# A change to a kernel

A Trainium2 kernel in raw Bass. Each change is traced through the code before it is run; then its result is given, and at the end why.

## The inputs

From the reference program:

~~~python
kernel_name = 'mk_flamingo_gated_d2_seqx_r4_f7f0a2'
~~~

The reference program's inputs, by name, type and shape:

~~~text
x: float32 [8, 256, 256]
ctx_1024: float32 [8, 120, 256]
mask_Bx1x1xS2_ff0: float32 [8, 1, 1, 120]
g_xattn: float32 [2]
g_ffn: float32 [2]
L0_xattn_Wq: float32 [256, 256]
L0_xattn_bq: float32 [256]
L0_xattn_Wk: float32 [256, 256]
L0_xattn_bk: float32 [256]
L0_xattn_Wv: float32 [256, 256]
L0_xattn_bv: float32 [256]
L0_xattn_Wo: float32 [256, 256]
L0_xattn_bo: float32 [256]
L0_ffn_router_w: float32 [256, 8]
L0_ffn_w_gate: float32 [8, 256, 688]
L0_ffn_w_up: float32 [8, 256, 688]
L0_ffn_w_down: float32 [8, 688, 256]
L1_xattn_Wq: float32 [256, 256]
L1_xattn_bq: float32 [256]
L1_xattn_Wk: float32 [256, 256]
L1_xattn_bk: float32 [256]
L1_xattn_Wv: float32 [256, 256]
L1_xattn_bv: float32 [256]
L1_xattn_Wo: float32 [256, 256]
L1_xattn_bo: float32 [256]
L1_ffn_router_w: float32 [8, 256]
L1_ffn_w1_all: float32 [8, 256, 256]
L1_ffn_w2_all: float32 [8, 256, 256]
~~~

## The kernel

This version passes the check below. Parts that the changes do not touch are left out, as marked.

~~~python
from contextlib import ExitStack
import concourse.bass as bass
from concourse import mybir
F32 = mybir.dt.float32
BF16 = mybir.dt.bfloat16
I32 = mybir.dt.int32
U32 = mybir.dt.uint32
ALU = mybir.AluOpType
ACT = mybir.ActivationFunctionType
X = mybir.AxisListType.X
P = 128
NEG = -1000000000.0
def need(eng, sem, value):
    if not isinstance(value, int) or value > 0:
        eng.wait_ge(sem, value)
def apart(eng, passed, *waits):
    for sem, v in waits:
        need(eng, sem, v)
    if any(not isinstance(v, int) for _, v in waits):
        eng.sem_inc(passed, 1)
def flamingo_kernel(nc, x, ctx_rows, mask, g_xattn, g_ffn, attn_w, attn_b, router_w, experts, out):
    NB, S, D = x.shape
    K = ctx_rows.shape[1]
    H = 16
    DH = D // H
    HP = P // DH
    KT = D // P
    NT = NB * S // P
    QT = S // P
    NU = NT
    Q4 = 32
    NE = router_w[0].shape[1]
# ... lines 33 to 44 left out
    with es:
        def sb(name, shape, dt=F32):
            return es.enter_context(nc.sbuf_tensor(name, shape, dt))
        def sem(name):
            return es.enter_context(nc.semaphore(name))
# ... lines 50 to 52 left out
        wr = sb("wr", [P, 2, KT, NE])
# ... lines 54 to 64 left out
        kT_all = w_all[:, kv_at:kv_at + NB * KT * K].rearrange("p (b m k) -> p b m k", b=NB, m=KT)
        v_early = sb("v_early", [P, 2, HP, 3, DH])
        v_late = w_all[:, kv_at + NB * KT * K:kv_at + NB * KT * K + (NB - 2) * HP * 3 * DH].rearrange(
# ... lines 68 to 71 left out
        ctxT = w_all[:, (NE - 2) * EW[0]:(NE - 2) * EW[0] + KT * NB * K].rearrange("p (k b n) -> p k b n", k=KT, b=NB)
        m4 = sb("m4", [P, P])
        cT = sb("cT", [P, 2, KT, P])
# ... lines 75 to 81 stand in the diff
        xn1T = share[:, 2560:3072].rearrange("p (k s) -> p k s", k=KT)
        xg = share[:, 0:768].rearrange("p (u d) -> p u d", u=U3)
        xgT = share[:, 768:1024].rearrange("p (k n) -> p k n", k=KT)
        act_sb = share[:, 1024:1712]
        h_sb = share[:, 1712:2400]
        hT = share[:, 2400:3168].rearrange("p (c n) -> p c n", c=6)
        y_sb = share[:, 3168:3936].rearrange("p (u d) -> p u d", u=U3)
        zrow = y_sb[:, 1, :]
# ... lines 90 to 95 stand in the diff
        rstd1 = sb("rstd1", [P, 2, QT])
        nm1 = sb("nm1", [P, 2, QT])
        st2 = sb("st2", [P, QT, 6])
# ... lines 99 to 102 left out
        jc, be, sbx = (share[:, 2048 + n * MAX_BLOCKS:2048 + (n + 1) * MAX_BLOCKS] for n in range(3))
        cmpb = share[:, 2400:2400 + MAX_BLOCKS * NE]
        logits = share[:, 3840:3856].rearrange("p (t e) -> p t e", t=2)
        topnow = share[:, 3856:3872].rearrange("p (t e) -> p t e", t=2)
        idx8 = share[:, 3872:3888].bitcast(U32).rearrange("p (t e) -> p t e", t=2)
        rk = share[:, 3888:3904].rearrange("p (t e) -> p t e", t=2)
# ... lines 109 to 112 left out
        maskb = sb("maskb", [P, 2, NE], BF16)
        cumb = sb("cumb", [P, NE], BF16)
# ... lines 115 to 127 left out
        wcomb = sb("wcomb", [P, NT, TOPK])
        ident = sb("ident", [P, P])
        hmask = sb("hmask", [P, HP])
# ... lines 131 to 137 stand in the diff
        eR = sb("eR", [P, NE])
        thr = sb("thr", [P, NT])
        jrow = sb("jrow", [P, MAX_BLOCKS])
        lower = sb("lower", [P, NE, NE])
        mhalf = sb("mhalf", [P, QT])
        ps = es.enter_context(nc.psum_tensor("ps", [P, 8, 512], F32))
# ... lines 144 to 161 left out
        C_g = sem("consts_pool")
# ... lines 163 to 166 left out
        C_bo = sem("output_bias_ready")
        C_e = sem("head_parity_ready")
        C_qs = sem("query_scale_ready")
# ... lines 170 to 187 stand in the diff
        a_xn1, a_xn2 = (sem(n) for n in ("xn1_ready", "xn2_ready"))
        d_r1, d_mask, d_rk, d_slot, d_cum = (sem(n) for n in ("route_step", "mask_ready", "rank_read", "slots_ready", "cum_ready"))
        d_r2 = sem("route2_step")
# ... lines 191 to 199 left out
        e_x, e_act, e_hT, e_hTv, e_y, e_h = (sem(n) for n in ("blkT_ready", "act_ready", "hT_ready_a", "hT_ready_v", "y_ready", "h_ready"))
        g_z = sem("zeros_ready")
        g_bias = sem("bias_added")
# ... lines 203 to 209 stand in the diff
        def at(u):
            return u // 2, u % 2 == 0, u // 2 + 1 < NB
        def run_blocks(eng, l, step):
# ... lines 213 to 236 left out
        def _(sp):
# ... lines 238 to 253 left out
            sp.dma_start(bv[:, :], v_b.unsqueeze(0).to_broadcast([P, D])).then_inc(L_vr, 16)
# ... lines 255 to 257 left out
            sp.dma_start(bo[:, :], o_b.unsqueeze(0).to_broadcast([P, D])).then_inc(L_gates, 16)
            sp.dma_start(wr[:, 0, :, :], router_w[0].rearrange("(k p) n -> p k n", p=P)).then_inc(L_vr, 16)
# ... lines 260 to 264 left out
            sp.dma_start(wr[:, 1, :, :], router_w[1].rearrange("(k p) n -> p k n", p=P)).then_inc(L_small1, 16)
            for l in range(2):
                for e in range(NE):
                    sp.wait_ge(p_o, NU * l + min(1 + 2 * e, NU - 2))
# ... lines 269 to 271 left out
                    if l == 0 and e == NE - 1:
                        sp.wait_ge(p_pv[1], NU)
# ... lines 274 to 293 left out
                if l == 0:
# ... lines 295 to 300 left out
                    sp.dma_start(bv[:, :], v_b.unsqueeze(0).to_broadcast([P, D])).then_inc(L_b1, 16)
                    sp.dma_start(bo[:, :], o_b.unsqueeze(0).to_broadcast([P, D])).then_inc(L_b1, 16)
# ... lines 303 to 315 left out
        def _(g):
            g.memset(ident[:], 0.0).then_inc(C_id, 1)
            g.memset(hmask[:], 1.0).then_inc(C_g, 1)
            g.memset(mhalf[:], -0.5).then_inc(C_g, 1)
            g.memset(sel[:], 0.0).then_inc(C_g, 1)
# ... lines 321 to 323 left out
            g.wait_ge(C_g, 3)
            g.affine_select(out=hmask[:], in_=hmask[:], compare_op=ALU.is_ge, fill=0.0, base=0,
                            pattern=[[-DH, HP]], channel_multiplier=1).then_inc(C_g, 1)
            g.affine_select(out=sel[:], in_=sel[:], compare_op=ALU.not_equal, fill=-1.0, base=0,
                            pattern=[[-1, 4], [0, K]], channel_multiplier=1).then_inc(C_g, 1)
            g.wait_ge(C_g, 5)
            g.affine_select(out=hmask[:], in_=hmask[:], compare_op=ALU.is_ge, fill=0.0, base=DH - 1,
                            pattern=[[DH, HP]], channel_multiplier=-1).then_inc(C_g, 1)
            for n in range(1, 4):
                g.affine_select(out=sel[:], in_=sel[:], compare_op=ALU.not_equal, fill=-1.0, base=-Q4 * n,
                                pattern=[[-1, 4], [0, K]], channel_multiplier=1).then_inc(C_g, 1)
# ... lines 335 to 353 stand in the diff
                                pattern=[[1, NE], [-1, NE]], channel_multiplier=0).then_inc(C_g, 1)
                ramp(iota8[:], NE, 1, 0, 0).then_inc(C_g, 1)
                ramp(eR[:], NE, REGION, 0, 0).then_inc(C_g, 1)
                ramp(thr[:], NT, P, 0, 0).then_inc(C_g, 1)
                ramp(jrow[:], MAX_BLOCKS, 1, 0, 0).then_inc(C_g, 1)
            def rstd(mv, ve, out_, nm, ready, s_ve, s_pw, v_, s_out):
                g.tensor_scalar(nm, mv[0], -1.0, None, ALU.mult).then_inc(s_ve, 1)
# ... lines 361 to 364 left out
                g.tensor_tensor(nm, nm, out_, ALU.mult).then_inc(s_out, 1)
# ... lines 366 to 377 left out
            def add_bias(B):
# ... lines 379 to 382 left out
                g.tensor_tensor(xb, xb, bo[:, :].unsqueeze(1).to_broadcast([P, QT, D]), ALU.add).then_inc(g_bias, 1)
# ... lines 384 to 389 left out
            def scatter(B):
                l, b = B // NB, B % NB
                g.wait_ge(d_slot, B + 1)
                for t in range(2):
                    for k in range(TOPK):
                        g.indirect_dma_start(xs_dram, bass.IndirectOffsetOnAxis(ap=slot_now[:, t, k:k + 1], axis=0),
                                             xn2[:, (NU * l + 2 * b + t) % 6, :], None).then_inc(D_sc, 16)
            for l in range(2):
                if l == 1:
                    for u in range(U3):
                        g.wait_ge(D_y[u], 16 * MAX_BLOCKS // U3)
                    g.wait_ge(d_yi, 1)
                    gather(0, 0)
                    gather(0, 1)
# ... lines 404 to 410 stand in the diff
                    late_consts()
                add_bias(NB * l)
                add_bias(NB * l + 1)
                for u in range(NU):
                    b, even, nxt = at(u)
                    B, G = NB * l + b, NU * l + u
                    if even:
# ... lines 418 to 438 left out
        def _(a):
# ... lines 440 to 442 left out
            a.dma_start(gates[:, 0:2], g_xattn.unsqueeze(0).to_broadcast([P, 2])).then_inc(L_gates, 16)
            a.dma_start(gates[:, 2:4], g_ffn.unsqueeze(0).to_broadcast([P, 2])).then_inc(L_gates, 16)
            a.wait_ge(C_mf, 1)
            for g in range(4):
                a.dma_start(mask_f[Q4 * g:Q4 * g + 3, :, :], mask.unsqueeze(0).to_broadcast([3, NB, K])).then_inc(L_mask, 16)
            a.dma_start(mask_col[0:K, :], mask.rearrange("b k -> k b"), allow_slow_non_contiguous=True).then_inc(L_mcol, 16)
            for l in range(2):
                def ctx_evac(h):
                    for k in range(KT):
                        a.wait_ge(p_ctx, 4 * l + 2 * h + k + 1)
                        a.copy(ctxT[:, k, 4 * h:4 * h + 4, :].rearrange("p b n -> p (b n)"),
                               ps[:, BANK_C[h][k], 0:4 * K]).then_inc(a_ctx, 1)
                def k_evac(h, m):
                    a.wait_ge(p_k, 4 * l + 2 * h + m + 1)
                    a.activation(kT_all[:, 4 * h:4 * h + 4, m, :], ps[:, BANK_K[l][h][m], 0:4 * K].rearrange("p (b n) -> p b n", b=4),
                                 ACT.Identity, bias=bk[:, l, m:m + 1]).then_inc(a_k, 1)
                def ln1_apply(B):
                    b, f = B % NB, B % 2
                    a.wait_ge(g_rs1, B + 1)
                    need(a, p_xnT, B)
                    for t in range(2):
                        i = a.activation(xn1[:, t, :], x_sb[:, 2 * b + t, :], ACT.Identity, bias=nm1[:, f, t:t + 1],
                                         scale=rstd1[:, f, t:t + 1])
                    i.then_inc(a_xn1, 1)
                def xnT_evac(B, bank):
                    a.wait_ge(p_xnT, B + 1)
                    need(a, p_q, 2 * B)
                    a.copy(xn1T[:, :, :], ps[:, bank, :].rearrange("p (k n) -> p k n", k=KT)).then_inc(a_xnT, 1)
                def q_evac(B, banks):
                    need(a, p_e, 2 * B - 2)
                    a.wait_ge(C_q, l + 1)
                    for m in range(KT):
                        a.wait_ge(p_q, 2 * B + m + 1)
                        for e in range(2):
# ... lines 477 to 486 stand in the diff
                    src = ps[0:K, 4 + 2 * h:6 + 2 * h, :]
                    dst = probs[0:K, h, :, :, :].rearrange("p g j q -> p g (j q)")
                    b = G % NU // 2
                    if l == 0:
                        a.activation(dst, src, ACT.Exp, bias=mask_col[0:K, b:b + 1]).then_inc(a_e[h], 1)
                    else:
                        a.activation(dst, src, ACT.Exp).then_inc(a_e[h], 1)
                def ln2_apply(G):
                    qt = G % 2
                    a.wait_ge(g_rs2, G + 1)
                    need(a, p_x2, G - 5)
                    need(a, D_sc, 64 * (G // 2 - 2))
                    a.activation(xn2[:, G % 6, :], x_sb[:, G % NU, :], ACT.Identity, bias=nm2[:, qt:qt + 1],
                                 scale=rstd2[:, qt:qt + 1]).then_inc(a_xn2, 1)
# ... lines 501 to 511 stand in the diff
                    ln1_apply(B0)
                    ctx_evac(0)
                    k_evac(0, 0)
                    k_evac(0, 1)
                    xnT_evac(B0, 2)
                    a.wait_ge(L_gates, 48)
                    a.activation(tg[:, :], gates[:, :], ACT.Tanh).then_inc(C_a, 1)
                    q_evac(B0, (3, 1))
                    ln1_apply(B0 + 1)
                    xnT_evac(B0 + 1, 6)
                    ctx_evac(1)
                else:
                    ctx_evac(0)
                    ctx_evac(1)
                    for h in range(2):
                        for m in range(KT):
                            k_evac(h, m)
                    ln1_apply(B0)
                    xnT_evac(B0, 2)
# ... lines 531 to 567 stand in the diff
                    J = MAX_BLOCKS * l + j
                    nq = len(UP[l]) // 2 or 1
                    if l == 0:
                        for q in range(2):
                            a.wait_ge(b_up, 4 * j + 2 * q + 1)
                            need(a, e_h, 2 * j - 1 + q)
# ... lines 574 to 581 left out
                    a.copy(hT[:, 0:n, :], ps[:, 4, 0:n * P].rearrange("p (c n) -> p c n", c=n)).then_inc(e_hT, 1)
                run_blocks(a, l, blk)
        @block.vector
        def _(v):
            v.memset(mask_f, 0.0).then_inc(C_mf, 1)
            v.memset(cumb[:], 0.0)
            def first_consts():
                v.wait_ge(C_g, 9)
# ... lines 590 to 593 left out
                v.tensor_scalar(qs[:, :], emask[:, :], 0.25, None, ALU.mult).then_inc(C_qs, 1)
                v.wait_ge(C_qs, 1)
            def query_bias(l):
                v.wait_ge(*((L_qk, 32) if l == 0 else (L_small1, 48)))
                v.tensor_tensor(bq4[:, l, :, :], bq[:, l, :].unsqueeze(2).to_broadcast([P, KT, 2]),
                                qs[:, :].unsqueeze(1).to_broadcast([P, KT, 2]), ALU.mult).then_inc(C_q, 1)
            def split_mask():
                v.wait_ge(L_mask, 64)
                v.wait_ge(C_e, 3)
                v.tensor_scalar(mask_f, mask_f, mk[:, 0:1], -NEG, ALU.mult, ALU.mult).then_inc(d_m, 1)
                v.wait_ge(d_m, 1)
                for part in range(1, 3):
                    v.tensor_copy(mask_hi, mask_f).then_inc(d_m, 1)
                    v.wait_ge(d_m, 2 * part)
                    v.scalar_tensor_tensor(out=mask_f, in0=mask_hi, scalar=mk[:, 1:2] if part == 1 else sel[:, 2, 0:1], in1=mask_f,
                                           op0=ALU.mult, op1=ALU.add).then_inc(d_m, 1)
                    v.wait_ge(d_m, 2 * part + 1)
                v.tensor_copy(mask3[:, :, :], mask_f).then_inc(d_m, 1)
            for l in range(2):
# ... lines 613 to 623 left out
                def combine(L, b):
                    v.wait_ge(D_gl[b], 64 * (L + 1))
                    for k in range(TOPK):
                        for t in range(2):
# ... lines 628 to 630 left out
                            v.scalar_tensor_tensor(out=xt, in0=yg[:, b, t, k, :], scalar=wcomb[:, 2 * b + t, k:k + 1],
                                                   in1=xt, op0=ALU.mult, op1=ALU.add).then_inc(d_comb if k else d_c1, 1)
                def values(B, bank):
                    b = B % NB
                    v.wait_ge(p_v, B + 1)
                    v.wait_ge(*((L_vr, 16) if l == 0 else (L_b1, 32)))
                    v.tensor_tensor(value_rows(b)[:, :, 0:3:2, :], ps[0:K, bank, 0:D].rearrange("p (g s d) -> p g s d", s=2, d=DH),
# ... lines 638 to 653 stand in the diff
                    v.wait_ge(g_bias, G // 2 + 1)
                    xt = x_sb[:, G % NU, :]
                    v.scalar_tensor_tensor(out=xt, in0=ps[:, 1, 0:D], scalar=tg[:, l:l + 1], in1=xt,
                                           op0=ALU.mult, op1=ALU.add).then_inc(d_o, 1)
                    v.wait_ge(d_o, G + 1)
                    v.bn_stats(st2[:, qt, :], xt).then_inc(d_st2, 1)
# ... lines 660 to 668 stand in the diff
                        v.wait_ge(d_r1, 7 * B + t + 1)
                        v.max_index(idx8[:, t, :], topnow[:, t, :], logits[:, t, :]).then_inc(d_r1, 1)
                    v.tensor_copy(top8[:, 2 * b:2 * b + 2, :], topnow[:, :, :]).then_inc(d_r1, 1)
                    v.wait_ge(d_r1, 7 * B + 5)
                    v.tensor_copy(idxf[:, :, :], idx8[:, :, 0:TOPK]).then_inc(d_r1, 1)
                    v.wait_ge(d_r1, 7 * B + 6)
                    oh = onehot[:, 2 * b:2 * b + 2, :, :]
                    v.tensor_tensor(oh, iota8[:, :].unsqueeze(1).unsqueeze(1).to_broadcast([P, 2, TOPK, NE]),
                                    idxf[:, :, :].unsqueeze(3).to_broadcast([P, 2, TOPK, NE]), ALU.is_equal).then_inc(d_r1, 1)
                    v.wait_ge(d_r1, 7 * B + 7)
                    need(v, p_rk, B)
                    need(v, d_cum, 2 * B)
                    v.tensor_tensor(maskb[:, :, :], oh[:, :, 0, :], oh[:, :, 1, :], ALU.add).then_inc(d_mask, 1)
# ... lines 682 to 688 stand in the diff
                                    rk[:, :, :].unsqueeze(2).to_broadcast([P, 2, TOPK, NE]), ALU.mult).then_inc(d_r2, 1)
                    v.tensor_tensor(cumb[:, :], cumb[:, :], maskb[:, 0, :], ALU.add).then_inc(d_cum, 1)
# ... lines 691 to 693 left out
                    v.tensor_tensor(cumb[:, :], cumb[:, :], maskb[:, 1, :], ALU.add).then_inc(d_cum, 1)
                    v.wait_ge(d_r2, 2 * B + 2)
                    need(v, D_sc, 64 * B)
                    v.tensor_copy(slot_now[:, :, :], slotf[:, 2 * b:2 * b + 2, :]).then_inc(d_slot, 1)
                B0, G0 = NB * l, NU * l
                if l == 0:
# ... lines 700 to 704 left out
                    v.tensor_scalar(mask_col[0:K, :], mask_col[0:K, :], NEG, None, ALU.mult).then_inc(C_v, 2)
# ... lines 706 to 708 left out
                    v.tensor_scalar(bo[:, :], bo[:, :], tg[:, l:l + 1], None, ALU.mult).then_inc(C_bo, 1)
                else:
                    query_bias(1)
                    v.wait_ge(L_b1, 32)
                    v.tensor_scalar(bo[:, :], bo[:, :], tg[:, l:l + 1], None, ALU.mult).then_inc(C_bo, 1)
# ... lines 714 to 723 left out
                row_max(G0, 0)
                row_max(G0, 1)
                if l == 0:
                    values(B0 + 1, 4)
                for u in range(NU):
                    b, even, nxt = at(u)
                    B, G = B0 + b, G0 + u
                    if u + 1 < NU:
                        row_max(G + 1, 0)
# ... lines 733 to 754 stand in the diff
                v.wait_ge(d_r1, 7 * NB * (l + 1))
                v.tensor_copy(zsum[:, :], top8[:, :, 0]).then_inc(d_tm, 1)
# ... lines 757 to 761 left out
                v.tensor_tensor(c16, cnt[:, :].unsqueeze(2).to_broadcast([P, NE, NT]),
                                thr[:, :].unsqueeze(1).to_broadcast([P, NE, NT]), ALU.is_gt).then_inc(d_f, 1)
# ... lines 764 to 767 left out
                v.tensor_tensor(c8, lower[:, :, :], bc(nb[:, :], NE), ALU.mult).then_inc(d_f, 1)
# ... lines 769 to 781 left out
                v.tensor_tensor(cj, cj, bc(sbk[:, :], MAX_BLOCKS), ALU.mult).then_inc(d_f, 1)
# ... lines 783 to 787 left out
                v.tensor_scalar(jc[:, :], jc[:, :], float(P), -float(REGION), ALU.mult, ALU.add).then_inc(d_f, 1)
                v.wait_ge(d_f, F + 14)
                v.scalar_tensor_tensor(out=xrow_i[:, :], in0=be[:, :], scalar=float(REGION), in1=jc[:, :],
                                       op0=ALU.mult, op1=ALU.add).then_inc(d_f, 1)
                v.tensor_scalar(woff_i[:, :], be[:, :], float(EW[l]), -float(EW[l]), ALU.mult, ALU.add).then_inc(d_f, 1)
# ... lines 793 to 795 left out
                v.scalar_tensor_tensor(out=yoff[:, :], in0=sbk[:, :], scalar=float(P), in1=eR[:, :],
                                       op0=ALU.mult, op1=ALU.subtract).then_inc(d_f, 1)
                v.wait_ge(d_f, F + 18)
                c32 = cmpb[:, 0:NT * TOPK * NE].rearrange("p (n e) -> p n e", e=NE)
                v.tensor_tensor(c32, onehot[:, :, :, :].rearrange("p t k e -> p (t k) e"), bc(yoff[:, :], NT * TOPK),
                                ALU.mult).then_inc(d_f, 1)
# ... lines 802 to 805 left out
                v.memset(cumb[:], 0.0).then_inc(d_f, 1)
                v.wait_ge(d_f, F + 21)
                v.tensor_copy(yslot_i[:, :, :], yslot[:, :, :]).then_inc(d_yi, 1)
                def blk(j, u, i, first, last):
# ... lines 810 to 812 left out
                    if l == 0:
                        for q in range(2):
# ... lines 815 to 817 left out
                            v.tensor_tensor(h_sb[:, 344 * q:344 * q + 344], act_sb[:, 344 * q:344 * q + 344],
                                            ps[:, 2 * q + 1, 0:344], ALU.mult).then_inc(e_h, 1)
                    else:
                        v.wait_ge(e_act, 2 * MAX_BLOCKS + j + 1)
                        v.wait_ge(b_hT, 2 * MAX_BLOCKS + j)
                        v.tensor_tensor(h_sb[:, 0:HID[1]], act_sb[:, 0:HID[1]], act_sb[:, 0:HID[1]], ALU.mult).then_inc(e_h, 1)
# ... lines 824 to 848 left out
                v.scalar_tensor_tensor(out=zsum[:, :], in0=zsum[:, :], scalar=1e-6 if l == 0 else 0.0, in1=wcomb[:, :, 0],
                                       op0=ALU.mult, op1=ALU.add).then_inc(C_v, 1)
                v.wait_ge(C_v, 2 + 6 * l + 3)
                v.reciprocal(zsum[:, :], zsum[:, :]).then_inc(C_v, 1)
                v.wait_ge(C_v, 2 + 6 * l + 4)
                v.tensor_scalar(zsum[:, :], zsum[:, :], tg[:, 2 + l:3 + l], None, ALU.mult).then_inc(C_v, 1)
                v.wait_ge(C_v, 2 + 6 * l + 5)
                v.tensor_tensor(wcomb[:, :, :], e01, zsum[:, :].unsqueeze(2).to_broadcast([P, NT, TOPK]), ALU.mult).then_inc(C_v, 1)
# ... lines 857 to 861 left out
        def _(t):
            t.wait_ge(C_id, 2)
            for l in range(2):
# ... lines 865 to 878 left out
                def v_proj(B, bank):
                    b = B % NB
                    t.wait_ge(a_ctx, 4 * l + 2 * (b // 4) + 2)
                    for k in range(KT):
                        i = t.matmul(ps[0:K, bank, 0:D], ctxT[:, k, b, :], w_att[:, 2, k, :], start=(k == 0), stop=(k == KT - 1))
                    i.then_inc(p_v, 1)
                def x_t(B, bank):
                    t.wait_ge(a_xn1, B + 1)
                    for k in range(KT):
                        for q in range(QT):
                            i = t.transpose(ps[:, bank, k * S + q * P:k * S + (q + 1) * P], xn1[:, q, k * P:(k + 1) * P], ident[:, :])
                    i.then_inc(p_xnT, 1)
                def q_proj(B, m, bank):
                    t.wait_ge(a_xnT, B + 1)
                    for k in range(KT):
                        i = t.matmul(ps[:, bank, 0:S], w_att[:, 0, k, m * P:(m + 1) * P], xn1T[:, k, :],
                                     start=(k == 0), stop=(k == KT - 1))
                    i.then_inc(p_q, 1)
                def scores(G):
                    b, qt, f = G % NU // 2, G % 2, G // 2 % 2
                    t.wait_ge(a_q, G // 2 + 1)
                    t.wait_ge(a_k, 4 * l + 2 * (b // 4) + 2)
                    if l == 0:
                        for g in range(4):
                            rows = slice(Q4 * g, Q4 * g + Q4)
                            t.matmul(ps[:, g, 0:4 * K].rearrange("p (j k) -> p j k", j=4), ones[rows, :],
                                     mask3[rows, b:b + 1, :].to_broadcast([Q4, 4, K]), start=True, stop=False)
                    for j in range(4):
                        for g in range(4):
                            rows = slice(Q4 * g, Q4 * g + Q4)
                            i = t.matmul(ps[:, g, j * K:(j + 1) * K], qT[rows, f, j // 2, j % 2, qt * P:(qt + 1) * P],
                                         kT_all[rows, b, j // 2, :], start=(l == 1), stop=(l == 1 or j == 3))
# ... lines 911 to 918 stand in the diff
                            t.matmul(ps[0:K, 4 + g, 2 * m * P:2 * (m + 1) * P].rearrange("p (e q) -> p e q", e=2),
                                     kT_all[rows, b, m, :], qT[rows, f, m, :, qt * P:(qt + 1) * P], start=True, stop=False)
                        for j in (2 * m, 2 * m + 1):
                            for g in range(4):
                                rows = slice(Q4 * g, Q4 * g + Q4)
# ... lines 924 to 933 stand in the diff
                    if h == 0:
                        t.wait_ge(d_v, G // 2 + 1)
                    for e in range(2):
# ... lines 937 to 976 stand in the diff
                    t.wait_ge(L_wk, 16)
                    k_proj(0, 0)
                    k_proj(0, 1)
                    x_t(B0, 2)
                    t.wait_ge(L_wq, 16)
                    for m in range(KT):
# ... lines 983 to 989 stand in the diff
                    v_proj(B0 + 1, 4)
                    t.wait_ge(d_v, 1)
                    x_t(B0 + 1, 6)
                    ctx_t(1)
                else:
# ... lines 995 to 1005 left out
                    t.wait_ge(C_vz, 1)
                    v_proj(B0, 6)
                    v_proj(B0 + 1, 7)
                    for b in (2, 3):
                        t.wait_ge(d_v, B0 + b - 1)
                        v_proj(B0 + b, 6 + b % 2)
                    t.wait_ge(L_wq, 32)
                    t.wait_ge(a_k, 4 * l + 4)
                    x_t(B0, 2)
                    for b in (4, 5):
                        t.wait_ge(d_v, B0 + b - 1)
                        v_proj(B0 + b, 6 + b % 2)
                    for m in range(KT):
                        q_proj(B0, m, (3, 1)[m])
                    for b in (6, 7):
                        t.wait_ge(d_v, B0 + b - 1)
                        v_proj(B0 + b, 6 + b % 2)
# ... lines 1023 to 1097 stand in the diff
                t.wait_ge(d_rk, NB * (l + 1))
                t.matmul(ps[:, 7, 0:NE], ones[:, :], cumb[:, :], start=True, stop=True).then_inc(f_cnt, 1)
                t.wait_ge(d_f, 16 + 22 * l)
                t.wait_ge(L_exp, 16 * (4 * NE if l == 0 else 4 * NE + 2 * NE))
                def block_t(j, u, i):
                    J = MAX_BLOCKS * l + j
                    t.wait_ge(L_xg[u], 16 * i + (16 + 16 * (MAX_BLOCKS // U3) * l))
                    need(t, e_x, J)
                    for k in range(KT):
                        i = t.transpose(ps[:, 7, k * P:(k + 1) * P], xg[:, u, k * P:(k + 1) * P], ident[:, :])
# ... lines 1108 to 1174 left out
    I = {k: np.asarray(v) for k, v in inputs.items()}
# ... lines 1176 to 1192 left out
~~~

## The check

Each version is built for the chip and then run in the instruction-level simulator with its race detector on. The run must end, and the outputs must be finite and agree with the reference within bounds. A version can fail by a data race, a semaphore race, a deadlock, NaN or inf, wrong values, a read of memory that it has not written, or a refusal by the build. The simulator fills memory that was never written with NaN and refuses most reads of bytes that still belong to an earlier tile.

## Change 1, to the kernel above

~~~diff
--- before.py
+++ after.py
@@ -75,7 +75,7 @@
         xn2 = sb("xn2", [P, 6, D])
         share = sb("share", [P, 3968])
         probs = share[:, 0:2048].rearrange("p (h g j q) -> p h g j q", h=2, g=2, j=4)
-        rec = share[:, 3072:3328]
+        ctx_n = share[:, 3072:3328]
         mT = share[:, 3328:3456]
         xn2T = share[:, 3456:3712].rearrange("p (k n) -> p k n", k=KT)
         xn1 = share[:, 2048:2560].rearrange("p (t d) -> p t d", t=QT)
@@ -90,6 +90,8 @@
         yg = w_all[:, NE * EW[1]:NE * EW[1] + NB * QT * TOPK * D].rearrange("p (b t k d) -> p b t k d", b=NB, t=QT, k=TOPK)
         mask_f = share[:, 0:NB * K].rearrange("p (b k) -> p b k", b=NB)
         mask_hi = share[:, NB * K:NB * K + NB * K // 2].bitcast(BF16).rearrange("p (b k) -> p b k", b=NB)
+        ctx_q = sb("ctx_q", [P, 2, 2 * (P + DH)])
+        recT = sb("recT", [P, 2, 2, 4])
         st1 = sb("st1", [P, 2, QT, 6])
         mv1 = sb("mv1", [P, 2, QT, 2])
         ve1 = sb("ve1", [P, 2, QT])
@@ -131,7 +133,6 @@
         emask = sb("emask", [P, 2])
         sel = sb("sel", [P, 4, K])
         mk = sb("mk", [P, 2])
-        ones_pad = sb("ones_pad", [P, 2, 2 * DH])
         tri = sb("tri", [P, P], BF16)
         ones = sb("ones", [P, P], BF16)
         iota8 = sb("iota8", [P, NE])
@@ -170,18 +171,18 @@
         C_vz = sem("value_gaps_zeroed")
         p_k, p_xnT, p_q, p_v, p_ctx = (sem(n) for n in ("k_psum", "xn1T_psum", "q_psum", "v_psum", "ctxT_psum"))
         p_s = sem("scores_psum")
-        p_m = [sem(f"maxT_psum_half{h}") for h in range(2)]
+        p_m = sem("maxT_psum")
         p_e = sem("shifted_scores_psum")
         p_pv = [sem(f"ctx_psum_half{h}") for h in range(2)]
         p_o = sem("o_psum")
         p_x2, p_lg, p_rk = (sem(n) for n in ("xn2T_psum", "logits_psum", "rank_psum"))
         a_k, a_xnT, a_q, a_ctx = (sem(n) for n in ("k_sb_ready", "xn1T_ready", "q_ready", "ctxT_ready"))
-        a_m = [sem(f"maxT_ready_half{h}") for h in range(2)]
+        a_m = sem("maxT_ready")
         a_e = [sem(f"probs_ready_half{h}") for h in range(2)]
-        a_x2, a_lg = (sem(n) for n in ("xn2T_ready", "logits_ready"))
+        a_x2 = sem("xn2T_ready")
         d_max = [sem(f"max_ready_half{h}") for h in range(2)]
-        d_rec = [sem(f"reciprocal_ready_half{h}") for h in range(2)]
-        d_c = [sem(f"cT_ready_half{h}") for h in range(2)]
+        d_ct, d_rec, d_cn, d_c = (sem(n) for n in ("ctx_by_query", "reciprocal_ready", "ctx_divided", "cT_ready"))
+        d_lg = sem("logits_ready")
         d_v = sem("values_ready")
         d_o, d_st2, d_mv2 = (sem(n) for n in ("residual_ready", "stats2_ready", "meanvar2_ready"))
         d_st1, d_mv1 = (sem(n) for n in ("stats1_ready", "meanvar1_ready"))
@@ -203,7 +204,7 @@
         d_yi = sem("result_indices_ready")
         block = es.enter_context(nc.Block())
         BANK_C = ((0, 1), (5, 7))
-        BANK_K = (((4, 5), (2, 2)), ((4, 2), (0, 1)))
+        BANK_K = (((4, 5), (7, 7)), ((4, 2), (0, 1)))
         def value_rows(b):
             return v_early[0:K, b, :, :, :] if b < 2 else v_late[0:K, b - 2, :, :, :]
         FILL_V = {0: 2, 1: 3, 4: 4, 5: 5, 6: 6, 7: 7}
@@ -335,19 +336,15 @@
                 g.wait_ge(C_g, 6 + n)
             g.memset(ones[:], 1.0).then_inc(C_g, 1)
             g.memset(m4[:], 0.0).then_inc(C_g, 1)
-            g.memset(ones_pad[:], 0.0).then_inc(C_g, 1)
-            g.memset(v_early[:, :, :, 1, :], 0.0).then_inc(C_g, 1)
-            g.memset(v_late[:, :, :, 1, :], 0.0).then_inc(C_g, 1)
-            g.wait_ge(C_g, 13)
-            for e in range(2):
-                g.memset(ones_pad[:, e, e * DH:(e + 1) * DH], 1.0).then_inc(C_g, 1)
+            g.memset(v_early[:, :, :, 1, :], 1.0).then_inc(C_g, 1)
+            g.memset(v_late[:, :, :, 1, :], 1.0).then_inc(C_g, 1)
             def ramp(t, n, step, base, per):
                 return g.iota(t, pattern=[[step, n]], base=base, channel_multiplier=per,
                               allow_small_or_imprecise_dtypes=True)
             def late_consts():
                 g.memset(tri[:], 1.0).then_inc(C_g, 1)
                 g.memset(lower[:], 1.0).then_inc(C_g, 1)
-                g.wait_ge(C_g, 18)
+                g.wait_ge(C_g, 15)
                 g.affine_select(out=tri[:], in_=tri[:], compare_op=ALU.is_ge, fill=0.0, base=-1,
                                 pattern=[[1, P]], channel_multiplier=-1).then_inc(C_g, 1)
                 g.affine_select(out=lower[:], in_=lower[:], compare_op=ALU.is_ge, fill=0.0, base=-1,
@@ -404,7 +401,7 @@
                     gather(0, 2)
                 g.memset(zrow, 0.0).then_inc(g_z, 1)
                 if l == 1:
-                    g.memset(v_late[:, :, :, 1, :], 0.0).then_inc(C_vz, 1)
+                    g.memset(v_late[:, :, :, 1, :], 1.0).then_inc(C_vz, 1)
                 ln1_rstd(NB * l)
                 ln1_rstd(NB * l + 1)
                 if l == 0:
@@ -477,10 +474,10 @@
                             i = a.activation(qT[:, B % 2, m, e, :], ps[:, banks[m], 0:S], ACT.Identity,
                                              bias=bq4[:, l, m, e:e + 1], scale=qs[:, e:e + 1])
                     i.then_inc(a_q, 1)
-                def max_evac(G, h):
-                    a.wait_ge(p_m[h], G + 1)
+                def max_evac(G):
+                    a.wait_ge(p_m, G + 1)
                     need(a, p_e, G)
-                    a.copy(mT[64 * h:64 * h + 64, :], ps[64 * h:64 * h + 64, 2 * h, 0:P]).then_inc(a_m[h], 1)
+                    a.copy(mT, ps[:, 0, 0:P]).then_inc(a_m, 1)
                 def exp(G, h):
                     a.wait_ge(p_e, G + 1)
                     need(a, p_pv[h], G)
@@ -501,11 +498,7 @@
                 def x2_evac(G):
                     a.wait_ge(p_x2, G + 1)
                     need(a, p_lg, G)
-                    a.copy(xn2T[:, :, :], ps[:, 3, 0:KT * P].rearrange("p (k n) -> p k n", k=KT)).then_inc(a_x2, 1)
-                def lg_evac(G):
-                    a.wait_ge(p_lg, G + 1)
-                    need(a, d_mask, G // 2)
-                    a.copy(logits[:, G % 2, :], ps[:, 3, 0:NE]).then_inc(a_lg, 1)
+                    a.copy(xn2T[:, :, :], ps[:, 6, 0:KT * P].rearrange("p (k n) -> p k n", k=KT)).then_inc(a_x2, 1)
                 B0, G0 = NB * l, NU * l
                 a.wait_ge(*((L_qk, 32) if l == 0 else (L_small1, 48)))
                 if l == 0:
@@ -531,37 +524,31 @@
                     q_evac(B0, (3, 1))
                     ln1_apply(B0 + 1)
                     xnT_evac(B0 + 1, 6)
-                max_evac(G0, 0)
-                max_evac(G0, 1)
+                max_evac(G0)
                 if l == 0:
                     a.wait_ge(C_v, 2)
                 for u in range(NU):
                     b, even, nxt = at(u)
                     B, G = B0 + b, G0 + u
+                    if not even and b + 2 < NB:
+                        ln1_apply(B + 2)
                     exp(G, 0)
                     exp(G, 1)
                     if u + 1 < NU:
-                        max_evac(G + 1, 0)
-                        max_evac(G + 1, 1)
+                        max_evac(G + 1)
+                    if even and nxt:
+                        q_evac(B + 1, (2, 3))
+                    if l == 0 and u in (2, 3):
+                        k_evac(1, u - 2)
                     if not even and b + 2 < NB:
-                        ln1_apply(B + 2)
+                        xnT_evac(B + 2, 2)
                     if u >= 2:
                         x2_evac(G - 2)
                     if u >= 1:
                         ln2_apply(G - 1)
-                    if even and nxt:
-                        q_evac(B + 1, (5, 7))
-                    if l == 0 and u in (2, 3):
-                        k_evac(1, u - 2)
-                    if not even and b + 2 < NB:
-                        xnT_evac(B + 2, 5)
-                    if u >= 2:
-                        lg_evac(G - 2)
                 x2_evac(G0 + NU - 2)
-                lg_evac(G0 + NU - 2)
                 ln2_apply(G0 + NU - 1)
                 x2_evac(G0 + NU - 1)
-                lg_evac(G0 + NU - 1)
                 a.wait_ge(d_f, 17 + 22 * l)
                 a.activation(top8[:, :, :], top8[:, :, :], ACT.Exp).then_inc(f_exp, 1)
                 def blk(j, u, i, first, last):
@@ -638,16 +625,27 @@
                                     bv[0:K, :].rearrange("p (g s d) -> p g s d", s=2, d=DH), ALU.add).then_inc(d_v, 1)
                 def row_max(G, h):
                     v.wait_ge(p_s, G + 1)
-                    need(v, p_m[h], G)
+                    need(v, p_m, G)
                     v.tensor_reduce(m4[:, :].rearrange("p (g r) -> p g r", r=Q4)[:, 2 * h:2 * h + 2, 0:4],
                                     ps[:, 2 * h:2 * h + 2, 0:4 * K].rearrange("p g (j k) -> p g j k", j=4), X,
                                     ALU.max).then_inc(d_max[h], 1)
-                def divide(G, h):
-                    v.wait_ge(p_pv[h], G + 1)
-                    v.reciprocal(rec[:, h * P:(h + 1) * P], ps[:, 4 + 2 * h, P:2 * P]).then_inc(d_rec[h], 1)
-                    v.wait_ge(d_rec[h], G + 1)
+                def divide(G):
+                    for h in range(2):
+                        v.wait_ge(p_pv[h], G + 1)
+                    v.transpose(ctx_q[:, :, 0:2 * P], ps[:, 4, :].rearrange("p (h c) -> p h c", h=2)).then_inc(d_ct, 1)
+                    v.wait_ge(d_ct, G + 1)
+                    v.reciprocal(recT[:, :, :, :], ctx_q[:, :, DH:2 * P - DH].rearrange("p h (e r) -> p h e r", e=2)[:, :, :, 0:3 * Q4 + 1:Q4]
+                                 ).then_inc(d_rec, 1)
+                    v.wait_ge(d_rec, G + 1)
+                    for h in range(2):
+                        i = v.tensor_tensor(ctx_n[:, h * P:(h + 1) * P].rearrange("p (b e d) -> p e b d", b=4, e=2),
+                                            ctx_q[:, h, :].rearrange("p (e r) -> p e r", e=2)[:, :, 0:4 * Q4].rearrange(
+                                                "p e (b c) -> p e b c", b=4)[:, :, :, 0:DH],
+                                            recT[:, h, :, :].unsqueeze(3).to_broadcast([P, 2, 4, DH]), ALU.mult)
+                    i.then_inc(d_cn, 1)
+                    v.wait_ge(d_cn, G + 1)
                     need(v, p_o, G - 1)
-                    v.tensor_tensor(cT[:, G % 2, h, :], ps[:, 4 + 2 * h, 0:P], rec[:, h * P:(h + 1) * P], ALU.mult).then_inc(d_c[h], 1)
+                    v.transpose(cT[:, G % 2, :, :].rearrange("p k q -> p (k q)"), ctx_n).then_inc(d_c, 1)
                 def residual(G):
                     qt = G % 2
                     v.wait_ge(p_o, G + 1)
@@ -660,9 +658,13 @@
                     v.wait_ge(d_st2, G + 1)
                     need(v, a_xn2, G - 1)
                     v.bn_aggr(mv2[:, qt, :], st2[:, qt, :]).then_inc(d_mv2, 1)
+                def logits_copy(G, bank):
+                    v.wait_ge(p_lg, G + 1)
+                    need(v, d_mask, G // 2)
+                    v.tensor_copy(logits[:, G % 2, :], ps[:, bank, 2 * P:2 * P + NE]).then_inc(d_lg, 1)
                 def route1(B):
                     b = B % NB
-                    v.wait_ge(a_lg, 2 * B + 2)
+                    v.wait_ge(d_lg, 2 * B + 2)
                     for t in range(2):
                         v.max(topnow[:, t, :], logits[:, t, :]).then_inc(d_r1, 1)
                     for t in range(2):
@@ -682,7 +684,7 @@
                 def route2(B):
                     b = B % NB
                     v.wait_ge(p_rk, B + 1)
-                    v.tensor_tensor(rk[:, :, :], ps[:, 0, 0:2 * NE].rearrange("p (t e) -> p t e", t=2),
+                    v.tensor_tensor(rk[:, :, :], ps[:, 3, 0:2 * NE].rearrange("p (t e) -> p t e", t=2),
                                     eR[:, :].unsqueeze(1).to_broadcast([P, 2, NE]), ALU.add).then_inc(d_rk, 1)
                     v.wait_ge(d_rk, B + 1)
                     v.tensor_tensor(prod[:, :, :, :], onehot[:, 2 * b:2 * b + 2, :, :],
@@ -733,22 +735,26 @@
                         row_max(G + 1, 1)
                     if u >= 1:
                         residual(G - 1)
-                    if even and b >= 2:
-                        route1(B - 2)
-                    divide(G, 0)
-                    divide(G, 1)
-                    if even and b >= 2:
+                    if u >= 3:
+                        logits_copy(G - 3, 1)
+                    if not even and b >= 2:
                         route2(B - 2)
                     if even and b + 2 < NB:
                         if l == 1:
                             combine(0, b + 2)
                             v.wait_ge(d_comb, 2 * (b + 2) + 2)
                         ln1_stats(B + 2)
+                    if even and b >= 2:
+                        route1(B - 2)
+                    divide(G)
                     if l == 0 and u in FILL_V:
-                        values(B0 + FILL_V[u], 2)
+                        values(B0 + FILL_V[u], 5)
+                logits_copy(G0 + NU - 3, 5)
+                route1(B0 + NB - 2)
                 residual(G0 + NU - 1)
-                route1(B0 + NB - 2)
                 route2(B0 + NB - 2)
+                logits_copy(G0 + NU - 2, 7)
+                logits_copy(G0 + NU - 1, 0)
                 route1(B0 + NB - 1)
                 route2(B0 + NB - 1)
                 bc = lambda t, n: t.unsqueeze(1).to_broadcast([P, n, NE])
@@ -911,8 +917,7 @@
                     i.then_inc(p_s, 1)
                 def shifted(G):
                     b, qt, f = G % NU // 2, G % 2, G // 2 % 2
-                    for h in range(2):
-                        t.wait_ge(a_m[h], G + 1)
+                    t.wait_ge(a_m, G + 1)
                     for m in range(KT):
                         for g in range(4):
                             rows = slice(Q4 * g, Q4 * g + Q4)
@@ -924,10 +929,10 @@
                                 i = t.matmul(ps[0:K, 4 + g, j * P:(j + 1) * P], sel[rows, j, :], mT[rows, :],
                                              start=False, stop=(j % 2 == 1))
                     i.then_inc(p_e, 1)
-                def max_t(G, h):
-                    t.wait_ge(d_max[h], G + 1)
-                    n = 64 * h + 64
-                    t.transpose(ps[0:n, 2 * h, 0:P], m4[:, 0:n], ident[:, :]).then_inc(p_m[h], 1)
+                def max_t(G):
+                    for h in range(2):
+                        t.wait_ge(d_max[h], G + 1)
+                    t.transpose(ps[:, 0, 0:P], m4[:, :], ident[:, :]).then_inc(p_m, 1)
                 def values(G, h):
                     b = G % NU // 2
                     t.wait_ge(a_e[h], G + 1)
@@ -937,40 +942,34 @@
                         for qd in range(4):
                             m, g = qd // 2, qd % 2
                             n = HP * m + 4 * h + 2 * g + e
-                            t.matmul(ps[Q4 * qd:Q4 * qd + Q4, 4 + 2 * h, 0:P],
-                                     value_rows(b)[:, n // 2, e:e + 2, :].rearrange("p s d -> p (s d)"),
-                                     probs[0:K, h, g, 2 * m + e, :], start=(e == 0), stop=(e == 1))
-                    for e in range(2):
-                        for qd in range(4):
-                            m, g = qd // 2, qd % 2
-                            i = t.matmul(ps[Q4 * qd:Q4 * qd + Q4, 4 + 2 * h, P:2 * P], ones_pad[0:K, e, :],
-                                         probs[0:K, h, g, 2 * m + e, :], start=(e == 0), stop=(e == 1))
+                            i = t.matmul(ps[Q4 * qd:Q4 * qd + Q4, 4, (2 * h + e) * P:(2 * h + e + 1) * P],
+                                         value_rows(b)[:, n // 2, e:e + 2, :].rearrange("p s d -> p (s d)"),
+                                         probs[0:K, h, g, 2 * m + e, :], start=True, stop=True)
                     i.then_inc(p_pv[h], 1)
                 def out_proj(G):
-                    for k in range(KT):
-                        t.wait_ge(d_c[k], G + 1)
+                    t.wait_ge(d_c, G + 1)
                     for k in range(KT):
                         i = t.matmul(ps[:, 1, 0:D], cT[:, G % 2, k, :], w_att[:, 3, k, :], start=(k == 0), stop=(k == KT - 1))
                     i.then_inc(p_o, 1)
                 def x2_t(G):
                     t.wait_ge(a_xn2, G + 1)
-                    need(t, a_lg, G)
+                    need(t, a_x2, G)
                     for k in range(KT):
-                        i = t.transpose(ps[:, 3, k * P:(k + 1) * P], xn2[:, G % 6, k * P:(k + 1) * P], ident[:, :])
+                        i = t.transpose(ps[:, 6, k * P:(k + 1) * P], xn2[:, G % 6, k * P:(k + 1) * P], ident[:, :])
                     i.then_inc(p_x2, 1)
-                def route(G):
+                def route(G, bank):
                     t.wait_ge(a_x2, G + 1)
                     for k in range(KT):
-                        i = t.matmul(ps[:, 3, 0:NE], xn2T[:, k, :], wr[:, l, k, :], start=(k == 0), stop=(k == KT - 1))
+                        i = t.matmul(ps[:, bank, 2 * P:2 * P + NE], xn2T[:, k, :], wr[:, l, k, :], start=(k == 0), stop=(k == KT - 1))
                     i.then_inc(p_lg, 1)
                 def ranks(B):
                     t.wait_ge(d_mask, B + 1)
                     need(t, d_cum, 2 * B)
-                    t.matmul(ps[:, 0, 0:NE], tri[:, :], maskb[:, 0, :], start=True, stop=False)
-                    t.matmul(ps[:, 0, 0:NE], ones[:, :], cumb[:, :], start=False, stop=True)
-                    t.matmul(ps[:, 0, NE:2 * NE], tri[:, :], maskb[:, 1, :], start=True, stop=False)
-                    t.matmul(ps[:, 0, NE:2 * NE], ones[:, :], maskb[:, 0, :], start=False, stop=False)
-                    t.matmul(ps[:, 0, NE:2 * NE], ones[:, :], cumb[:, :], start=False, stop=True).then_inc(p_rk, 1)
+                    t.matmul(ps[:, 3, 0:NE], tri[:, :], maskb[:, 0, :], start=True, stop=False)
+                    t.matmul(ps[:, 3, 0:NE], ones[:, :], cumb[:, :], start=False, stop=True)
+                    t.matmul(ps[:, 3, NE:2 * NE], tri[:, :], maskb[:, 1, :], start=True, stop=False)
+                    t.matmul(ps[:, 3, NE:2 * NE], ones[:, :], maskb[:, 0, :], start=False, stop=False)
+                    t.matmul(ps[:, 3, NE:2 * NE], ones[:, :], cumb[:, :], start=False, stop=True).then_inc(p_rk, 1)
                 B0, G0 = NB * l, NU * l
                 if l == 0:
                     ctx_t(0)
@@ -983,7 +982,7 @@
                         q_proj(B0, m, (3, 1)[m])
                     t.wait_ge(L_wv, 16)
                     v_proj(B0, 6)
-                    t.wait_ge(C_g, 16)
+                    t.wait_ge(C_g, 13)
                     t.wait_ge(d_m, 6)
                     scores(G0)
                     t.wait_ge(a_k, 2)
@@ -1023,75 +1022,71 @@
                     scores(G0)
                     t.wait_ge(d_v, B0 + NB - 1)
                     x_t(B0 + 1, 6)
-                max_t(G0, 0)
-                max_t(G0, 1)
+                max_t(G0)
                 t.wait_ge(L_wo, 32 * (l + 1))
                 t.wait_ge(*((L_vr, 32) if l == 0 else (L_small1, 48)))
                 for u in range(NU):
                     b, even, nxt = at(u)
                     B, G = B0 + b, G0 + u
                     if u + 1 < NU:
-                        for h in range(2):
-                            t.wait_ge(a_m[h], G + 1)
+                        t.wait_ge(a_m, G + 1)
                         if u >= 2:
                             t.wait_ge(d_o, G - 1)
-                        if u >= 3:
-                            t.wait_ge(a_lg, G - 2)
-                        if l == 0 and u - 1 in FILL_V:
-                            t.wait_ge(d_v, FILL_V[u - 1] + 1)
-                        if l == 0 and u - 1 in (2, 3):
-                            t.wait_ge(a_k, u)
-                        if not even and b >= 2:
-                            t.wait_ge(d_rk, B - 1)
+                        if u >= 4:
+                            t.wait_ge(d_lg, G - 3)
+                        t.wait_ge(a_xnT, min(B + 2, B0 + NB))
+                        if even and b >= 3:
+                            t.wait_ge(d_rk, B - 2)
                         scores(G + 1)
                     if u >= 1:
-                        for h in range(2):
-                            t.wait_ge(d_c[h], G)
-                    if even and u >= 2 or u == 0:
-                        t.wait_ge(a_xnT, min(B + 2, B0 + NB))
-                    if not even:
-                        t.wait_ge(a_q, min(B + 2, B0 + NB))
+                        t.wait_ge(d_ct, G)
+                    if u >= 3:
+                        t.wait_ge(a_x2, G - 2)
                     if l == 0 and u == 0:
                         t.wait_ge(a_ctx, 4)
                         t.wait_ge(d_v, 2)
+                    if l == 0 and u - 1 in FILL_V:
+                        t.wait_ge(d_v, FILL_V[u - 1] + 1)
+                    if l == 0 and u - 1 in (2, 3):
+                        t.wait_ge(a_k, u)
                     shifted(G)
+                    if u + 1 < NU:
+                        t.wait_ge(d_max[0], G + 2)
+                    if u >= 3:
+                        route(G - 3, 1)
                     if u >= 1:
-                        if u + 1 < NU:
-                            t.wait_ge(d_max[0], G + 2)
                         out_proj(G - 1)
                     if u + 1 < NU:
-                        max_t(G + 1, 0)
-                        max_t(G + 1, 1)
+                        t.wait_ge(d_max[1], G + 2)
+                    if even and nxt:
+                        q_proj(B + 1, 0, 2)
+                    if not even and b + 2 < NB:
+                        x_t(B + 2, 2)
+                    if not even and b >= 2:
+                        ranks(B - 2)
+                    if u + 1 < NU:
+                        max_t(G + 1)
+                    values(G, 0)
+                    if even and nxt:
+                        q_proj(B + 1, 1, 3)
+                    values(G, 1)
                     if u >= 2:
                         x2_t(G - 2)
-                    values(G, 0)
-                    if even and nxt:
-                        q_proj(B + 1, 0, 5)
-                    values(G, 1)
-                    if even and b >= 2:
-                        if u + 1 < NU:
-                            t.wait_ge(a_m[0], G + 2)
-                        ranks(B - 2)
                     if l == 0 and u in FILL_V:
-                        t.wait_ge(a_m[1], G + 2)
-                        v_proj(B0 + FILL_V[u], 2)
+                        v_proj(B0 + FILL_V[u], 5)
                     if l == 0 and u in (2, 3):
-                        t.wait_ge(a_m[1], G + 2)
                         k_proj(1, u - 2)
-                    if even and nxt:
-                        q_proj(B + 1, 1, 7)
-                    if not even and b + 2 < NB:
-                        x_t(B + 2, 5)
-                    if u >= 2:
-                        route(G - 2)
                 G1, B1 = G0 + NU - 1, B0 + NB - 1
+                route(G1 - 2, 5)
                 x2_t(G1 - 1)
+                t.wait_ge(d_o, G1)
+                t.wait_ge(d_lg, G1 - 2)
                 out_proj(G1)
-                route(G1 - 1)
                 t.wait_ge(d_rk, B1 - 1)
                 ranks(B1 - 1)
+                route(G1 - 1, 7)
                 x2_t(G1)
-                route(G1)
+                route(G1, 0)
                 t.wait_ge(d_rk, B1)
                 ranks(B1)
                 t.wait_ge(d_cum, 2 * NB * (l + 1))
~~~

### Trace

1. Hunks in order.
- `rec` becomes `ctx_n`, same columns 3072:3328.
- New `ctx_q` [128,2,288] and `recT`; `ones_pad` removed.
- `p_m`, `a_m` become single semaphores; `a_lg` becomes `d_lg`; `d_ct`, `d_rec`, `d_cn`, `d_c` replace the per-half lists.
- `BANK_K[0][1]` moves from bank 2 to 7.
- The gap slots of `v_early`/`v_late` hold 1.0; `C_g` waits become 15 and 13.
- ACT: one `max_evac`; x2 from bank 6; no logits copy; loop reordered.
- Vector: `divide` by two transposes, `logits_copy`, `route2` on odd trips from bank 3, fills from bank 5.
- PE: context in bank 4 only, logits in bank 1 (5, 7, 0 at the tail), q in (2,3), x_t in 2, ranks in 3, new waits.

2. Layout of the division. D=256, so DH=16 and HP=8. For e=0 the stationary slice is (value, ones): rows 0–15 of a quadrant hold context, 16–31 the sum. For e=1 it is (ones, value). The block transpose puts query i of block b at partition 32qd+i, column 128e+32b+r.
- Sums: columns 16:240 split as 2×112 with step 32 give 16+32b and 128+32b. Both are sums.
- Contexts: 288 split as 2×144 gives 32b+c and 144+32b+c, that is 128+32b+16+c. Both are contexts; the largest column read is 255, written.
- `ctx_n` column 128h+32b+16e+d transposes to partition 32qd+16e+d, query 32b+i. That is the old `cT` layout, where n = 8m+4h+2g+e.

3. Legality. VectorE transposes 32×32 blocks and may read PSUM; all outputs are SBUF. The multiply has three free dims, like the `onehot` compare. Each `values` matmul is a complete start/stop group on its own 128 columns of bank 4, so the Trainium skill's PSUM rule that `first_mm` clears bits but not data costs nothing. `ctx_q` and `recT` add about 2.3 KB less 256 B; the total cannot be formed from the printed lines. All 512 columns in four quadrants are written before `divide` waits both `p_pv`.

4. `C_g` counts: 9 after the three `sel` selects, ones 10, m4 11, early 12, late 13; PE waits 13. tri and lower make 15. Any further `C_g` wait lies in omitted lines.

5. Banks 4–7 before `shifted(G)`.
- Bank 4: `d_ct` ≥ G means the transpose of G−1 has read it.
- Bank 5: fills at u−1 are covered by `FILL_V[u - 1] + 1`.
- Bank 6: `x2_t(G-3)` ran at u−1; `a_x2` ≥ G−2 is its evacuation.
- Bank 7: at u=3, `a_k` ≥ 3; at u=4, ≥ 4, the two halves of `k_evac(1, ·)`.
- At u=0: `a_ctx` 4, `d_v` 2, and `a_xnT` ≥ 2 taken before `scores`.
Within a trip, the bank 4 and 5 writes follow `a_e[0]`, and 6 and 7 follow `a_e[1]`.

6. Banks 0–3 before `scores(G+1)`.
- Bank 0: `a_m` ≥ G+1.
- Bank 1: `d_o` ≥ G−1 covers `residual(G-2)`; `d_lg` ≥ G−3 covers `logits_copy(G-4)`.
- Bank 2 after an odd trip: with B'=B+1, `a_xnT` ≥ B'+2 covers `x_t(B+2)`.
- Banks 2 and 3 after an even trip: `scores(G+2)` waits `a_q` ≥ B+2, the q evacuation.
- Bank 3 after ranks: at b'=3, `d_rk` ≥ 1 is `route2(0)`.

7. Could `logits_copy(G-3, 1)` read bank 1 while `out_proj(G-1)` writes it? It follows `residual(G-1)` on VectorE, which waits `p_o` ≥ G. On PE `route(G-3, 1)` precedes `out_proj(G-1)`, so the bank is quiet at both reads.

8. Last trip u=NU−1 skips the `d_o` and `d_lg` waits. `d_ct` ≥ G comes from `divide(G-1)`; ahead of it VectorE waited `d_o` in `residual(G-2)` and `d_lg` ≥ G−3 in `route1` (trip NU−2, even). The missing waits are thus reached transitively.

9. Logits slots. Even trip: the copy of index 2B−3 needs `d_mask` ≥ B−2, set two trips earlier; `route1(B-2)` then needs `d_lg` ≥ 2B−2, reached in that trip. Odd trip: index 2B−2 needs `d_mask` ≥ B−1, set at the even trip. Every need precedes its own trip's wait.

10. Cycle hunt, odd trip. VectorE waits `p_rk` in `route2(B-2)` before `divide(G)`. PE reaches `ranks` after `out_proj(G-1)` and `x_t(B+2, 2)`; the latter needs `ln1_apply(B+2)`, now first on ACT. Its statistics were issued at the even trip. ACT's earlier work (k_evac at u=2, x2_evac, ln2_apply) needs PE work of earlier trips, Pool's rstd and, through `D_sc` in `ln2_apply`, Pool's scatters of batches up to B−4. `k_proj` follows `x2_t(G-2)`, which needs the previous trip's evacuation. No printed cycle.

11. Pool's loop body is omitted. If it placed `scatter(B-2)` ahead of the rstd for B+2, the later `route2` would close a ring: scatter waits `d_slot`, behind ranks, behind `x_t`, behind that rstd. The printed lines do not show the order, so this stays a risk without a finding.

12. Tail. PE: `route(G1-2, 5)`, `x2_t(G1-1)`, `out_proj(G1)`, ranks, `route(G1-1, 7)`, `x2_t(G1)`, `route(G1, 0)`. VectorE: copy from 5, `route1`, `residual`, `route2`, copies from 7 and 0. `x2_evac(G1-1)` needs `p_lg` ≥ G1−1, given by the first route; `x2_evac(G1)` needs G1, given by the second. `d_lg` ≥ G1−2 and `d_o` ≥ G1 guard bank 1. Banks 5 and 7 were released by `a_e`, bank 0 by `a_m`. The count matmul on bank 7 waits `d_rk`, which comes after both copies.

13. Buffers. `cT[G % 2]` is rewritten after `p_o` ≥ G−1, the reader G−2. `ctx_q` is rewritten after `d_cn` is waited. `ctx_n` is rewritten by the engine that read it, behind later VectorE waits. `mT` waits `p_e` ≥ G; `xn2T` waits `p_lg` ≥ G. `qT` waits `p_e` ≥ 2B for B+1, so `shifted(2B-1)` is past.

14. No fault follows from the printed lines. The riskiest new access is the shared bank 1, closed by `residual` standing ahead of `logits_copy` and by the `d_lg` wait before `scores`. The remaining doubts are Pool's unseen order and the space total. The forecast is a pass.

Verdict before the run: it passes the check (chance of passing: 71 in 100).

### Result

The version passed the check. It also gave the right result on a Trainium2 chip.

## Why change 1 passed

A near version failed with a data race:

~~~text
PsumBankConflict: PSUM bank conflict (core 0): PE WRITE(ps) and the earlier DVE READ(ps) both use PSUM bank 1, partitions 0-31, and nothing orders them: the earlier instruction is DVE instruction #310 and engine PE is only synchronized with DVE instructions through #309.
Prior Instruction I-3393 : DVE TensorCopy wait:S[mask_ready]>=6 out=[dt.float32@share_set+3848:[[3968, 128], [1, 8]]] in=[dt.float32@ps_set+768:[[4096, 128], [1, 8]]]  update:S[logits_ready]++1
[cut]
~~~

From that version to this one (the hunks that bear on the fault; 2 others are left out):

~~~diff
--- before.py
+++ after.py
@@ -659,8 +659,8 @@
                     need(v, a_xn2, G - 1)
                     v.bn_aggr(mv2[:, qt, :], st2[:, qt, :]).then_inc(d_mv2, 1)
-                def logits_copy(G):
+                def logits_copy(G, bank):
                     v.wait_ge(p_lg, G + 1)
                     need(v, d_mask, G // 2)
-                    v.tensor_copy(logits[:, G % 2, :], ps[:, 1, 2 * P:2 * P + NE]).then_inc(d_lg, 1)
+                    v.tensor_copy(logits[:, G % 2, :], ps[:, bank, 2 * P:2 * P + NE]).then_inc(d_lg, 1)
                 def route1(B):
                     b = B % NB
@@ -750,10 +750,10 @@
                     if l == 0 and u in FILL_V:
                         values(B0 + FILL_V[u], 5)
-                logits_copy(G0 + NU - 3)
+                logits_copy(G0 + NU - 3, 5)
                 route1(B0 + NB - 2)
                 residual(G0 + NU - 1)
                 route2(B0 + NB - 2)
-                logits_copy(G0 + NU - 2)
-                logits_copy(G0 + NU - 1)
+                logits_copy(G0 + NU - 2, 7)
+                logits_copy(G0 + NU - 1, 0)
                 route1(B0 + NB - 1)
                 route2(B0 + NB - 1)
@@ -958,8 +958,8 @@
                         i = t.transpose(ps[:, 6, k * P:(k + 1) * P], xn2[:, G % 6, k * P:(k + 1) * P], ident[:, :])
                     i.then_inc(p_x2, 1)
-                def route(G):
+                def route(G, bank):
                     t.wait_ge(a_x2, G + 1)
                     for k in range(KT):
-                        i = t.matmul(ps[:, 1, 2 * P:2 * P + NE], xn2T[:, k, :], wr[:, l, k, :], start=(k == 0), stop=(k == KT - 1))
+                        i = t.matmul(ps[:, bank, 2 * P:2 * P + NE], xn2T[:, k, :], wr[:, l, k, :], start=(k == 0), stop=(k == KT - 1))
                     i.then_inc(p_lg, 1)
                 def ranks(B):
@@ -1078,17 +1078,14 @@
                         k_proj(1, u - 2)
                 G1, B1 = G0 + NU - 1, B0 + NB - 1
+                route(G1 - 2, 5)
+                x2_t(G1 - 1)
+                t.wait_ge(d_o, G1)
                 t.wait_ge(d_lg, G1 - 2)
-                t.wait_ge(d_o, G1)
-                route(G1 - 2)
-                x2_t(G1 - 1)
                 out_proj(G1)
                 t.wait_ge(d_rk, B1 - 1)
                 ranks(B1 - 1)
-                t.wait_ge(d_lg, G1 - 1)
-                t.wait_ge(d_o, G1 + 1)
-                route(G1 - 1)
+                route(G1 - 1, 7)
                 x2_t(G1)
-                t.wait_ge(d_lg, G1)
-                route(G1)
+                route(G1, 0)
                 t.wait_ge(d_rk, B1)
                 ranks(B1)
~~~

The place most easily broken is bank 1 in the drain after the loop. With NB = 8, NU = 16 and G1 = 15 in the first layer, `out_proj(G1)` writes `ps[:, 1, 0:D]`. Here `route(G1 - 2, 5)` puts the logits of G = 13 in bank 5, so bank 1's last logits reader is the copy of 12. `t.wait_ge(d_lg, G1 - 2)` needs 13, which that copy supplies, and `t.wait_ge(d_o, G1)` covers the residual read of 14.

The near version kept G = 13 in bank 1 under the same `d_lg` count of 13. The message's read fits only that copy: `mask_ready>=6` is G//2 = 6, offset 3848 is the odd logits slot, and 768 is bank 1, column 256. The unnamed PE write is likely `out_proj(G1)`. Its `d_c` wait reaches `divide(G1)`, whose last transpose is likely #309, and the copy #310 follows it. The copy also stood before `residual(G0 + NU - 1)`, so no `p_o` wait ordered it behind that projection.

The message states the rule broken. The Trainium skill's PSUM page agrees: TensorE and VectorE on one bank and quadrant at once collide, even at disjoint columns. The near version on a chip: not run.

The later logits use banks 7 and 0, released by `a_e` and `a_m`.

The trace in hindsight. The forecast was right. Step 12 decided it: it lists `route(G1-2, 5)` ahead of `out_proj(G1)` and gives "`d_lg` ≥ G1−2 and `d_o` ≥ G1" as bank 1's guards, which recount to 13 and 15. It does not say that 13 suffices only because G = 13 left bank 1, and step 14 names the loop's use of the bank as riskiest. Steps 4 and 11 rested on left-out lines. The passing build settles the space doubt of step 3, and the completed run settles the Pool order of step 11 for this program.

To carry over. When a PSUM result is packed into free columns of a bank that another matmul writes, recount the drain after the loop: the next writer's wait must include the last copy out of that bank, or that copy must be ordered behind the writer, as `residual`'s `p_o` wait does in the loop, or that result must go elsewhere.
